# A change to a kernel

A Trainium2 kernel in raw Bass for eight cores. Each change is traced through the code before it is run; then its result is given, and at the end why.

## The inputs

From the reference program:

~~~python
kernel_name = 'mk_sandwich_d1_jaxref_1024_6fd208'
def setup_inputs(seed: int = 0):
    np.random.seed(seed)
    _w = jnp.asarray
    def _L0_attn_setup():
        import jax, jax.numpy as jnp
        import numpy as np
        _DENSE_LOCAL_W = 32
        _DYADIC = [48, 64, 96, 128, 192, 256, 384, 512, 768, 1024, 1536]
        OFFSETS = sorted(set(range(_DENSE_LOCAL_W + 1)) | set(_DYADIC))
        B, N, D, H = (2, 4096, 1024, 16)
        HD = D // H
        NEG = -1e+30
        def _shift(t, o):
            if o == 0:
                return t
            n = t.shape[2]
            return jnp.pad(t, ((0, 0), (0, 0), (o, 0), (0, 0)))[:, :, :n]
        key = jax.random.key(seed)
        ks = jax.random.split(key, 9)
        alphas = jnp.linspace(0.2, 2.0, H)
        delta = jnp.log1p(jnp.asarray(OFFSETS, dtype=jnp.float32))
        pos_bias = -delta[:, None] * alphas[None, :]
        return {'x': jax.random.normal(ks[0], (B, N, D), jnp.float32), 'qkv_w': jax.random.normal(ks[1], (3 * D, D), jnp.float32) * 0.02, 'qkv_b': jax.random.normal(ks[2], (3 * D,), jnp.float32) * 0.01, 'out_w': jax.random.normal(ks[3], (D, D), jnp.float32) * 0.02, 'out_b': jnp.zeros((D,), jnp.float32), 'gate_w': jax.random.normal(ks[4], (D, D), jnp.float32) * 0.02, 'gate_b': jnp.zeros((D,), jnp.float32), 'pos_bias': pos_bias, 'scale_embed': jax.random.normal(ks[5], (len(OFFSETS), HD), jnp.float32) * 0.02, 'if_gain': 1.0 + jax.random.normal(ks[6], (H,), jnp.float32) * 0.05}
    _L0_attn_in = _L0_attn_setup()
    def _L0_ffn_setup():
        import jax, jax.numpy as jnp
        import numpy as np
        OUT_FEATURES = 512
        IN_FEATURES = 512
        def _unfold_tt(G1, G2):
            W = jnp.einsum('abcd,cefg->abefdg', G1, G2)
            return W.reshape(OUT_FEATURES, IN_FEATURES)
        key = jax.random.key(seed)
        ks = jax.random.split(key, 5)
        std = np.sqrt(2.0 / IN_FEATURES).astype(np.float32)
        x = jax.random.normal(ks[0], (8, 4096, 2 * IN_FEATURES), dtype=jnp.float32)
        G1_R = jax.random.uniform(ks[1], (1, 32, 4, 32), jnp.float32, -std, std)
        G2_R = jax.random.uniform(ks[2], (4, 16, 1, 16), jnp.float32, -std, std)
        G1_I = jax.random.uniform(ks[3], (1, 32, 4, 32), jnp.float32, -std, std)
        G2_I = jax.random.uniform(ks[4], (4, 16, 1, 16), jnp.float32, -std, std)
        bias_real = jnp.zeros((OUT_FEATURES,), jnp.float32)
        bias_imag = jnp.zeros((OUT_FEATURES,), jnp.float32)
        return {'x': x, 'G1_R': G1_R, 'G2_R': G2_R, 'G1_I': G1_I, 'G2_I': G2_I, 'bias_real': bias_real, 'bias_imag': bias_imag}
    _L0_ffn_in = _L0_ffn_setup()
    _d = {
        "L0_attn_x": _L0_attn_in["x"],
        "L0_attn_qkv_w": _L0_attn_in["qkv_w"],
        "L0_attn_qkv_b": _L0_attn_in["qkv_b"],
        "L0_attn_out_w": _L0_attn_in["out_w"],
        "L0_attn_out_b": _L0_attn_in["out_b"],
        "L0_attn_gate_w": _L0_attn_in["gate_w"],
        "L0_attn_gate_b": _L0_attn_in["gate_b"],
        "L0_attn_pos_bias": _L0_attn_in["pos_bias"],
        "L0_attn_scale_embed": _L0_attn_in["scale_embed"],
        "L0_attn_if_gain": _L0_attn_in["if_gain"],
        "L0_ffn_G1_R": _L0_ffn_in["G1_R"],
        "L0_ffn_G2_R": _L0_ffn_in["G2_R"],
        "L0_ffn_G1_I": _L0_ffn_in["G1_I"],
        "L0_ffn_G2_I": _L0_ffn_in["G2_I"],
        "L0_ffn_bias_real": _L0_ffn_in["bias_real"],
        "L0_ffn_bias_imag": _L0_ffn_in["bias_imag"],
    }
    _x0 = _d["L0_attn_x"]
    _d["L0_attn_x"] = jax.random.normal(jax.random.fold_in(jax.random.key(seed), 1), (2, 8192, 1024), dtype=_x0.dtype)
    del _x0
    return _d
~~~

## The kernel

This version passes the check below.

~~~python
import contextlib
from collections import defaultdict
import numpy as np
import concourse.bass as bass
import concourse.mybir as mybir
from concourse.bass_utils import run_bass_kernel_spmd
F32 = mybir.dt.float32
F16 = mybir.dt.float16
AF = mybir.ActivationFunctionType
ALU = mybir.AluOpType
AX = mybir.AxisListType
B, N, D, H, HD = 2, 8192, 1024, 16, 64
TOK, HALO, TOT = 2048, 1536, 3584
NG = TOT // 512
NQ = TOK // 128
NU = 16
DENSE = list(range(33))
DYAD = [48, 64, 96, 128, 192, 256, 384, 512, 768, 1024, 1536]
OIDX = {o: i for i, o in enumerate(DENSE + DYAD)}
SLOT_OFF = [32 - s for s in range(33)] + [48] + \
           [256, 192, 128, 64] + [1536, 1024, 512] + [384, 96] + [768]
NS = len(SLOT_OFF)
CGROUPS = [(34, 4, 40, 2), (38, 3, 0, 16), (41, 2, 36, 9), (43, 1, 24, 1)]
LRUN, CRUN = 49, 47
WK = 112
ROW = H * WK
SKEW = ROW + 16
PIMG = 128 * 29696
NEG = -30000.0
CC = 48 + 128 + NS
ENGINES = ("sync", "tensor", "vector", "scalar", "gpsimd")
class Queues:
    def __init__(self):
        self.q = {e: [] for e in ENGINES}
        self.count = defaultdict(int)
    def op(self, eng, fn, *waits, done=True):
        tok = None
        if done:
            self.count[eng] += 1
            tok = (eng, self.count[eng])
        self.q[eng].append((fn, waits, tok, 1))
        return tok
    def dma(self, eng, slot, out, in_, *waits):
        self.count[slot] += 16
        tok = (slot, self.count[slot])
        self.q[eng].append((lambda e: e.dma_start(out=out, in_=in_), waits, tok, 16))
        return tok
    def emit(self, nc, stack):
        sems = {s: stack.enter_context(nc.semaphore("s_" + s)) for s in self.count}
        with nc.Block() as block:
            for eng in ENGINES:
                def body(e, ops=self.q[eng]):
                    seen = {}
                    for fn, waits, tok, amount in ops:
                        for w in waits:
                            if w is not None and seen.get(w[0], 0) < w[1]:
                                e.wait_ge(sems[w[0]], w[1])
                                seen[w[0]] = w[1]
                        if fn is None:
                            continue
                        ins = fn(e)
                        if tok is not None:
                            ins.then_inc(sems[tok[0]], amount)
                on_engine(block, eng)(body)
def on_engine(block, eng):
    return {"sync": block.sync, "tensor": block.tensor, "vector": block.vector,
            "scalar": block.scalar, "gpsimd": block.gpsimd}[eng]
def sv(h, off, *dims, p0=0, np_=128):
    pitch = h.shape[1]
    return bass.AP(h, p0 * pitch + off, [[pitch, np_]] + [list(d) for d in dims])
def build_program():
    nc = bass.Bass("TRN2", target_bir_lowering=False)
    t = {}
    def din(name, shape, dtype=F32):
        t[name] = nc.dram_tensor(name, shape, dtype, kind="ExternalInput")
    def dint(name, shape, dtype=F16):
        t[name] = nc.dram_tensor(name, shape, dtype, kind="Internal")
    din("xs", [TOT, D])
    for w in ("wk", "wq", "wg"):
        din(w, [4, 128, 2048])
    din("wv", [2, 128, 4096])
    din("wo", [128, 8192])
    din("consts", [128, CC])
    din("ob2", [2, D]); din("fb2", [2, D])
    din("pbm", [NU, 128, H * NS], F16)
    din("g1", [2, 4, 128, 128]); din("g2", [2, 128, 64])
    t["out"] = nc.dram_tensor("out", [TOK, D], F32, kind="ExternalOutput")
    dint("vimg", [TOT * D])
    dint("simg", [NQ * 128 * SKEW + 1024])
    dint("cimg", [NU * 128 * ROW + 1024])
    dint("plimg", [PIMG])
    dint("pcimg", [PIMG])
    dint("wbimg", [128 * 8192])
    es = contextlib.ExitStack()
    qs_ = Queues()
    op, dma = qs_.op, qs_.dma
    def sb(name, cols, dtype=F16):
        return es.enter_context(nc.sbuf_tensor(name, [128, cols], dtype))
    rk = sb("rk", 8 * TOT)
    rq = sb("rq", 8 * TOK)
    ry = sb("ry", 5 * 4096)
    rw0, rw1, rw2 = sb("rw0", 8192), sb("rw1", 8192), sb("rw2", 8192)
    rx = sb("rx", 3 * 1024, F32)
    rt = sb("rt", 2 * 1024)
    rv = sb("rv", 2 * 1024)
    rs = sb("rs", 2 * ROW)
    idb = sb("idb", 128)
    seb = sb("seb", NS)
    sel = sb("sel", 128)
    cst = sb("cst", CC, F32)
    zt = sb("zt", 1024)
    stt_ = sb("stt", 96, F32)
    smx = sb("smx", 48, F32)
    ps = es.enter_context(nc.psum_tensor("ps", [128, 4096], F32))
    ph = ps.bitcast(F16)
    kbc, qbc, gbc, vbc, hifg = (cst[:, 8 * i:8 * i + 8] for i in range(5))
    epsc = stt_[:, 95:96]
    bank = [None] * 8
    cl = dma("scalar", "cl", cst[:], t["consts"].ap())
    z0 = op("gpsimd", lambda e: e.memset(zt[:], 0.0))
    eps = op("vector", lambda e: e.memset(epsc, 1e-5))
    op("scalar", lambda e: e.activation(stt_[:, 94:95], epsc, AF.Sqrt), eps)
    def constants():
        op("vector", lambda e: e.tensor_copy(idb[:], cst[:, 48:176]), cl)
        op("vector", lambda e: e.tensor_scalar(seb[:], cst[:, 176:176 + NS], 8.0, None, ALU.mult))
        op("vector", lambda e: e.tensor_scalar(qbc, qbc, 0.125, None, ALU.mult))
        op("vector", lambda e: e.tensor_scalar(gbc, gbc, 0.5, None, ALU.mult))
        return op("vector", lambda e: e.tensor_scalar(hifg, hifg, 0.5, None, ALU.mult))
    xtok, xfree = {}, {}
    XB = [rx[:, i * 1024:(i + 1) * 1024] for i in range(3)] + [rv.bitcast(F32)[:, 0:1024]]
    XB += [rw1.bitcast(F32)[:, i * 1024:(i + 1) * 1024] for i in range(4)]
    def xr(tt):
        return XB[tt] if tt < 8 else XB[tt % 4]
    def x_load(tt):
        if tt < NG * 4:
            i = tt if tt < 8 else tt % 4
            xtok[tt] = dma("sync", f"xa{i}", xr(tt),
                           bass.AP(t["xs"], tt * 128 * D, [[D, 128], [1, D]]), xfree.get(tt))
    wkt, wqt, gts = {}, {}, []
    for i in range(8):
        x_load(i)
    def w_load(dst, name, n, *waits):
        c = 8192 // n
        return {i: dma("gpsimd", f"{name}{i}", dst[:, i * c:(i + 1) * c], t[name].ap()[i], *waits) for i in range(n)}
    def w_part(dst, name, i, *waits):
        return dma("gpsimd", f"{name}{i}", dst[:, i * 2048:(i + 1) * 2048], t[name].ap()[i], *waits)
    rqf = rq.bitcast(F32)
    GOFF = [oc * 1024 + 256 for oc in (5, 4)]
    wkt[0] = w_part(rw0, "wk", 0, xtok[0])
    wkt[1] = w_part(rw0, "wk", 1, xtok[2])
    wkt[2] = w_part(rw0, "wk", 2)
    wkt[3] = w_part(rw0, "wk", 3)
    def g_load(ri, *waits):
        gts.append((dma("gpsimd", f"ga{ri}", sv(rqf, GOFF[ri], [128, 4], [1, 128]),
                        bass.AP(t["g1"], ri * 4 * 128 * 128, [[128, 128], [128 * 128, 4], [1, 128]]), *waits),
                    dma("gpsimd", f"gb{ri}", sv(rqf, GOFF[ri] + 512, [1, 64]), t["g2"].ap()[ri])))
    for ri in range(2):
        g_load(ri)
    zeros = []
    for name in ("plimg", "pcimg"):
        o = 0
        while o < PIMG:
            n = min(128 * 4096, PIMG - o) // 128
            zeros.append((name, o, n))
            o += 128 * n
    zl = [None]
    def zero_fill(tok):
        if zeros:
            name, o, n = zeros.pop(0)
            src = sv(zt, 0, [0, n // 1024], [1, 1024])
            zl[0] = dma("scalar", "zero", bass.AP(t[name], o, [[n, 128], [1, n]]), src, z0, tok)
    AOFF, TOFF = 7 * 1024 + 256, 6 * 1024 + 256
    acc, tmp = sv(rqf, AOFF, [1, 512]), sv(rqf, TOFF, [1, 512])
    accw, tmpw = sv(rqf, AOFF, [16, 32], [1, 16]), sv(rqf, TOFF, [16, 32], [1, 16])
    W16 = [sv(rq, 2 * o + 1024, [1, 512]) for o in (AOFF, TOFF)]
    wst = {"tok": None, "free": [None, None], "n": 0}
    def w_step(k):
        ri, ic = k // 4, k % 4
        go, tk = GOFF[ri], wst["tok"]
        for c in range(4):
            a = sv(rqf, go + ic * 128 + c * 32, [1, 32], [0, 16])
            b = sv(rqf, go + 512 + c * 16, [0, 32], [1, 16])
            dst = accw if c == 0 else tmpw
            tk = op("gpsimd", lambda e, o_=dst, a_=a, b_=b: e.tensor_tensor(o_, a_, b_, ALU.mult), *gts[ri], tk)
            if c:
                tk = op("gpsimd", lambda e: e.tensor_tensor(acc, acc, tmp, ALU.add), tk)
        outs = [(1.0, [(ic, 0), (4 + ic, 1)])] if ri == 0 else \
               [(1.0, [(ic, 1)]), (-1.0, [(4 + ic, 0)])]
        last = tk
        for sign, places in outs:
            i = wst["n"] % 2
            wst["n"] += 1
            tk = op("gpsimd", lambda e, g=sign, w=W16[i]: e.tensor_scalar(w, acc, g, 0.0, ALU.mult, ALU.add),
                    last, wst["free"][i])
            for icg, oh in places:
                wst["free"][i] = dma("gpsimd", f"wb{i}", bass.AP(
                    t["wbimg"], icg * 1024 + oh * 512, [[8192, 128], [1, 512]]), W16[i], tk)
        wst["tok"] = tk
    y1t_tok, y1t_free = {}, [None, None]
    y1tok = {}
    trfree = [None]
    ysl = [(rw2, 0), (rw2, 4096)] + [(ry, i * 4096) for i in range(5)]
    def stats(src0, src1, base, *waits):
        st = [stt_[:, base:base + 6], stt_[:, base + 6:base + 12]]
        op("vector", lambda e: e.bn_stats(st[0], src0), *waits, done=False)
        b1 = op("vector", lambda e: e.bn_stats(st[1], src1))
        a = op("vector", lambda e: e.bn_aggr(stt_[:, base + 12:base + 14], stt_[:, base:base + 12]), b1)
        return a
    def ln_1(tt):
        x = xr(tt)
        base = (tt % 2) * 16
        a = stats(x[:, 0:512], x[:, 512:1024], base, xtok[tt])
        return op("scalar", lambda e: e.activation(stt_[:, base + 14:base + 15], stt_[:, base + 13:base + 14],
                                                   AF.Sqrt, bias=epsc), a, y1t_tok.get(tt - 2))
    def ln_2(tt, sq):
        x = xr(tt)
        y = rt[:, (tt % 2) * 1024:(tt % 2 + 1) * 1024]
        base = (tt % 2) * 16
        rstd, nmr, mean = (stt_[:, base + k:base + k + 1] for k in (14, 15, 12))
        r = op("vector", lambda e: e.reciprocal(rstd, rstd), sq)
        m = op("vector", lambda e: e.tensor_scalar(nmr, mean, rstd, -1.0, ALU.mult, ALU.mult), r)
        n = op("scalar", lambda e: e.activation(y, x, AF.Identity, bias=nmr, scale=rstd), m, y1t_free[tt % 2])
        y1t_tok[tt] = n
        nxt = tt + 8 if tt < 4 else tt + 4
        if nxt >= 8 and not 4 <= tt < 8:
            xfree[nxt] = n
            x_load(nxt)
    def ln_3(tt):
        g = tt // 4
        y = rt[:, (tt % 2) * 1024:(tt % 2 + 1) * 1024]
        for c in range(8):
            tp = op("tensor", lambda e, c=c: e.transpose(ph[:, 3 * 1024 + c * 128:3 * 1024 + (c + 1) * 128],
                                                         y[:, c * 128:(c + 1) * 128], idb[:]),
                    y1t_tok[tt], trfree[0], cc, done=(c == 7))
        y1t_free[tt % 2] = tp
        yt, yo = ysl[g]
        dst = sv(yt, yo + (tt % 4) * 128, [512, 8], [1, 128])
        src = sv(ph, 3 * 1024, [128, 8], [1, 128])
        trfree[0] = op("vector", lambda e: e.tensor_copy(dst, src), tp)
        y1tok[tt] = trfree[0]
    pjn, pjbanks = [0], [3]
    kev, qev = {}, {}
    vst = [None, None]
    vtok = {}
    def pj_bank():
        b = pjn[0] % pjbanks[0]
        pjn[0] += 1
        return b
    def fm_chunk(w, wt, g, oc, evict):
        b = pj_bank()
        yt, yo = ysl[g]
        for ic in range(8):
            wof = (oc // 2) * 2048 + ic * 256 + (oc % 2) * 128
            mm = op("tensor", lambda e, ic=ic, wof=wof: e.matmul(
                ps[:, b * 512:(b + 1) * 512], w[:, wof:wof + 128],
                yt[:, yo + ic * 512:yo + (ic + 1) * 512], start=(ic == 0), stop=(ic == 7)),
                wt[oc // 2], bank[b], *(y1tok[4 * g + j] for j in range(4)), done=(ic == 7))
        bank[b] = evict(ps[:, b * 512:(b + 1) * 512], mm)
        return mm
    def k_chunk(g, oc):
        def ev(src, mm):
            kev[g, oc] = op("scalar", lambda e: e.activation(
                rk[:, oc * TOT + g * 512:oc * TOT + (g + 1) * 512], src, AF.Identity, bias=kbc[:, oc:oc + 1]), mm, cc)
            return kev[g, oc]
        return fm_chunk(rw0, wkt, g, oc, ev)
    def q_chunk(g, oc):
        def ev(src, mm):
            qev[g, oc] = op("scalar", lambda e: e.activation(
                rq[:, oc * TOK + (g - 3) * 512:oc * TOK + (g - 2) * 512], src, AF.Identity,
                bias=qbc[:, oc:oc + 1], scale=0.125), mm, cc, *((wst["tok"], *wst["free"]) if g >= 4 else ()))
            return qev[g, oc]
        return fm_chunk(rw1, wqt, g, oc, ev)
    def v_chunk(tt, half, eng):
        g, s = tt // 4, tt % 2
        b = pj_bank()
        src = ps[:, b * 512:(b + 1) * 512]
        for ic in range(8):
            yt, yo = ysl[g]
            yo += ic * 512 + (tt % 4) * 128
            mm = op("tensor", lambda e, ic=ic, yo=yo: e.matmul(
                src, yt[:, yo:yo + 128], rw0[:, half * 4096 + ic * 512:half * 4096 + (ic + 1) * 512],
                start=(ic == 0), stop=(ic == 7)), wvt[half], bank[b], y1tok[tt], done=(ic == 7))
        dst = rv[:, s * 1024 + half * 512:s * 1024 + (half + 1) * 512]
        if eng == "scalar":
            bank[b] = op("scalar", lambda e: e.copy(dst, src), mm, vst[s])
        else:
            bank[b] = op("vector", lambda e: e.tensor_copy(dst, src), mm, vst[s])
        vtok[tt, half] = bank[b]
        if half == 1:
            vst[s] = dma("scalar", f"v{s}", bass.AP(t["vimg"], tt * 128 * D, [[D, 128], [1, D]]),
                         rv[:, s * 1024:(s + 1) * 1024], vtok[tt, 0], vtok[tt, 1])
            vdone[tt] = vst[s]
        return mm
    vdone, wvt = {}, {}
    qkn, rsn = [0], [0]
    rsfree = [None, None]
    sdone, cdone = {}, {}
    rstok = {}
    def qk_pair():
        b = 4 + 2 * (qkn[0] % 2)
        qkn[0] += 1
        return b
    def evict(eng, dst, src, *waits):
        if eng == "scalar":
            return op("scalar", lambda e: e.copy(dst, src), *waits)
        return op(eng, lambda e: e.tensor_copy(dst, src), *waits)
    def s_chunk(b, slot, c8, eng, mm):
        dst = sv(rs, slot * ROW + c8 * 8, [16, WK], [2, 4], [1, 2])
        src = sv(ps, b * 512, [1, WK], [WK, 4], [512, 2])
        bank[b] = bank[b + 1] = evict(eng, dst, src, mm, rsfree[slot])
        return bank[b]
    def local_chunk(qt, c8, eng):
        slot = (rsn[0] // 2) % 2
        rsn[0] += 1
        b = qk_pair()
        g = 3 + qt // 4
        n0 = qt * 128
        for hpl in range(4):
            hp = 4 * c8 + hpl
            for hb in range(2):
                for r in range(2):
                    mm = op("tensor", lambda e, hp=hp, hpl=hpl, hb=hb, r=r: e.matmul(
                        ps[hb * 64:(hb + 1) * 64, (b + r) * 512 + hpl * WK:(b + r) * 512 + (hpl + 1) * WK],
                        rq[r * 64:(r + 1) * 64, hp * TOK + n0 + hb * 64:hp * TOK + n0 + hb * 64 + 64],
                        rk[r * 64:(r + 1) * 64, hp * TOT + HALO + n0 + hb * 64 - 48:
                           hp * TOT + HALO + n0 + hb * 64 + 64],
                        start=True, stop=True, tile_position=(r * 64, hb * 64)),
                        bank[b], bank[b + 1], kev[g, hp], qev[g, hp], done=(hpl == 3 and hb == 1 and r == 1))
        rstok[c8] = s_chunk(b, slot, c8, eng, mm)
        if c8 == 1:
            for hb in range(2):
                rsfree[slot] = dma("sync", f"s{slot}",
                                   bass.AP(t["simg"], (qt * 128 + hb * 64) * SKEW, [[ROW, 64], [1, ROW]]),
                                   rs[hb * 64:(hb + 1) * 64, slot * ROW:(slot + 1) * ROW], rstok[0], rstok[1])
            sdone[qt] = rsfree[slot]
    sq = {}
    for i in range(6):
        if i < 5:
            sq[i] = ln_1(i)
        if i == 1:
            cc = constants()
        if 1 <= i < 5:
            ln_2(i - 1, sq[i - 1])
        if i >= 2:
            ln_3(i - 2)
    work = []
    for g in range(NG):
        work += [(k_chunk, g, oc) for oc in range(8)]
        if g >= 3:
            work += [(q_chunk, g, oc) for oc in range(8)]
    qk = []
    for n, (chunk, g, oc) in enumerate(work):
        tt = 4 + n // 2
        if n % 2 == 0:
            if n and tt - 1 < NG * 4:
                ln_3(tt - 1)
            if tt < NG * 4:
                ln_2(tt, sq[tt])
        elif tt + 1 < NG * 4:
            sq[tt + 1] = ln_1(tt + 1)
        mm = chunk(g, oc)
        if n % 4 == 3:
            k = n // 4
            if k < 8:
                w_step(k)
            if 1 <= k < 5:
                wqt[k - 1] = w_part(rw1, "wq", k - 1, mm, y1t_tok[3 + k])
            if k >= 3:
                zero_fill(mm)
        if chunk is k_chunk:
            lastk = mm
        elif oc == 7:
            qk += [(qt, c8) for qt in range((g - 3) * 4, (g - 2) * 4) for c8 in range(2)]
        if n % 2 == 1 and qk:
            local_chunk(*qk.pop(0), "vector")
    lastq = mm
    assert not zeros
    vst[0] = vst[1] = y1t_tok[NG * 4 - 1]
    wvt.update(w_load(rw0, "wv", 2, lastk))
    wgt = {}
    LB = [rw1[:, i * 784:(i + 1) * 784] for i in range(2)]
    CB = [rw1[:, 1568 + i * 752:1568 + (i + 1) * 752] for i in range(2)]
    PM = [rw1[:, 3072 + i * 704:3072 + (i + 1) * 704] for i in range(2)]
    PP = [rw1[:, 4480 + i * 704:4480 + (i + 1) * 704] for i in range(2)]
    QS = [rw1[:, 5888 + i * 704:5888 + (i + 1) * 704] for i in range(3)] + \
         [rt[:, i * 704:(i + 1) * 704] for i in range(2)] + [rx.bitcast(F16)[:, 4864:4864 + 704]]
    TB = [rx[:, i * 704:(i + 1) * 704] for i in range(2)]
    TH = [rx[:, 2048 + i * 512:2048 + (i + 1) * 512] for i in range(2)]
    NQS = len(QS)
    qsfree = [lastq] * NQS
    qstok = {}
    s1done, pdone, scat = {}, {}, {}
    gath = {}
    def coarse_qk(u, c8):
        slot = (rsn[0] // 2) % 2
        rsn[0] += 1
        b = qk_pair()
        for hpl in range(4):
            hp = 4 * c8 + hpl
            for k in range(2):
                for r in range(2):
                    mm = op("tensor", lambda e, hp=hp, hpl=hpl, k=k, r=r: e.matmul(
                        ps[k * 64:(k + 1) * 64, (b + r) * 512 + hpl * WK:(b + r) * 512 + (hpl + 1) * WK],
                        sv(rq, hp * TOK + 2 * u + k, [32, 64], p0=r * 64, np_=64),
                        sv(rk, hp * TOT + 2 * u + k, [32, WK], p0=r * 64, np_=64),
                        start=True, stop=True, tile_position=(r * 64, k * 64)),
                        bank[b], bank[b + 1], kev[6, 7], qev[6, 7], done=(hpl == 3 and k == 1 and r == 1))
        rstok[c8] = s_chunk(b, slot, c8, "scalar", mm)
        if c8 == 1:
            rsfree[slot] = dma("scalar", f"s{slot}", bass.AP(t["cimg"], u * 128 * ROW, [[ROW, 128], [1, ROW]]),
                               rs[:, slot * ROW:(slot + 1) * ROW], rstok[0], rstok[1])
            cdone[u] = rsfree[slot]
        return mm
    def coarse_qs(u):
        b = qk_pair()
        for hp in range(8):
            for k in range(2):
                for r in range(2):
                    mm = op("tensor", lambda e, hp=hp, k=k, r=r: e.matmul(
                        ps[k * 64:(k + 1) * 64, (b + r) * 512 + hp * NS:(b + r) * 512 + (hp + 1) * NS],
                        sv(rq, hp * TOK + 2 * u + k, [32, 64], p0=r * 64, np_=64),
                        seb[r * 64:(r + 1) * 64, :], start=True, stop=True, tile_position=(r * 64, k * 64)),
                        bank[b], bank[b + 1], cc, done=(hp == 7 and k == 1 and r == 1))
        s = u % NQS
        dst = sv(QS[s].tensor, QS[s].offset, [NS, 2], [2 * NS, 8], [1, NS])
        src = sv(ps, b * 512, [512, 2], [NS, 8], [1, NS])
        bank[b] = bank[b + 1] = qstok[u] = evict("scalar", dst, src, mm, qsfree[s])
        return mm
    def gather(v):
        s = v % 2
        for k in range(2):
            gl = dma("gpsimd", f"gl{s}",
                     sv(rw1, s * 784, [1, 16 * LRUN], p0=k * 64, np_=64),
                     bass.AP(t["simg"], (2 * v + k) * SKEW, [[32 * SKEW, 64], [1, 16 * LRUN]]),
                     *(sdone[q] for q in range(NQ)), s1done.get(v - 2), lastq)
        for k in range(2):
            gc = dma("gpsimd", f"gc{s}",
                     sv(rw1, 1568 + s * 752, [1, 16 * CRUN], p0=k * 64, np_=64),
                     bass.AP(t["cimg"], (2 * v + k) * 64 * ROW, [[SKEW, 64], [1, 16 * CRUN]]),
                     cdone[v], s1done.get(v - 2))
        gp = dma("gpsimd", f"gp{s}", PM[s], t["pbm"].ap()[v], s1done.get(v - 2), lastq)
        gath[v] = (gl, gc, gp)
    mxd, Zd, rzd = (smx[:, 16 * i:16 * i + 16] for i in range(3))
    expt = {}
    def softmax_a(v):
        s = v % 2
        L, C, T, Q = LB[s], CB[s], TB[s], QS[v % NQS]
        T3 = T.rearrange("p (h s) -> p h s", h=16)
        gl, gc, gp = gath[v]
        def logits(slot0, n, src, first):
            o_ = sv(rx, T.offset + slot0, [NS, 16], [1, n])
            q_ = sv(Q.tensor, Q.offset + slot0, [NS, 16], [1, n])
            return op("vector", lambda e: e.scalar_tensor_tensor(o_, q_, 1.0, src, ALU.add, ALU.mult),
                      *first)
        w = (gl, gc, qstok[v], pdone.get(v - 2))
        logits(0, 33, sv(rw1, L.offset + 16 * 16, [1, 16], [16, 33]), w)
        logits(33, 1, sv(rw1, L.offset, [1, 16], [16, 1]), ())
        for s0, n, p0, st in CGROUPS:
            a = logits(s0, n, sv(rw1, C.offset + p0 * 16, [1, 16], [st * 16, n]), ())
        qsfree[v % NQS] = a
        s1done[v] = op("vector", lambda e: e.tensor_tensor(T, T, PM[s], ALU.add), a, gp)
        m = op("vector", lambda e: e.tensor_reduce(mxd, T3, AX.X, ALU.max), s1done[v])
        mb = sv(smx, 0, [1, 16], [0, NS])
        d = op("vector", lambda e: e.tensor_tensor(T3, T3, mb, ALU.subtract), m)
        expt[v] = op("scalar", lambda e: e.activation(T, T, AF.Exp), d)
    def softmax_b(v):
        P_, T = PP[v % 2], TB[v % 2]
        T3 = T.rearrange("p (h s) -> p h s", h=16)
        z = op("vector", lambda e: e.tensor_reduce(Zd, T3, AX.X, ALU.add), expt[v])
        rz = op("vector", lambda e: e.reciprocal(rzd, Zd), z)
        po = P_.rearrange("p (s h) -> p s h", h=16)
        ti = sv(rx, T.offset, [1, NS], [NS, 16])
        rb = sv(smx, 32, [0, NS], [1, 16])
        pdone[v] = op("vector", lambda e: e.tensor_tensor(po, ti, rb, ALU.mult), rz, scat.get(v - 2))
    def scatter(v):
        P_ = PP[v % 2]
        sem = f"sc{v % 2}"
        for k in range(2):
            c = 2 * v + k
            dma("sync", sem, bass.AP(t["plimg"], c * SKEW + 256, [[32 * SKEW, 64], [1, 528]]),
                P_[k * 64:(k + 1) * 64, 0:528], pdone[v], zl[0])
            dma("sync", sem, bass.AP(t["plimg"], c * SKEW, [[32 * SKEW, 64], [1, 16]]),
                P_[k * 64:(k + 1) * 64, 528:544])
        for s0, n, p0, st in CGROUPS:
            scat[v] = dma("sync", sem,
                          bass.AP(t["pcimg"], v * 128 * SKEW + p0 * 16, [[SKEW, 128], [st * 16, n], [1, 16]]),
                          P_[:, s0 * 16:(s0 + n) * 16].rearrange("p (s h) -> p s h", h=16))
    CF = 0
    PR = [16384 + i * ROW for i in range(2)]
    PH = 16384 + 2 * ROW
    VB = [16384 + 3 * ROW + i * 2048 for i in range(3)]
    PT = [rv, rs]
    prfree, vbfree, ptfree, phfree = [()] * 2, [None] * 3, [None] * 2, [None] * 2
    raw, vld, pcp, ptt = {}, {}, {}, {}
    def raw_load(U, *waits):
        s, kind, idx = U % 2, "cl"[U // NU], U % NU
        img = t["plimg"] if kind == "l" else t["pcimg"]
        for half in range(2):
            raw[U] = dma("sync", f"bp{s}", sv(rk, PR[s], [1, ROW], p0=half * 64, np_=64),
                         bass.AP(img, (idx * 128 + half * 64) * SKEW, [[ROW, 64], [1, ROW]]), *prfree[s], *waits)
    def v_load(U):
        s, kind, idx = U % 3, "cl"[U // NU], U % NU
        for half in range(2):
            if kind == "l":
                src = bass.AP(t["vimg"], (HALO + idx * 128 + half * 64 - 48) * D, [[D, WK], [1, D]])
            else:
                src = bass.AP(t["vimg"], (2 * idx + half) * D, [[32 * D, WK], [1, D]])
            vld[U] = dma("sync", f"bv{s}", sv(rk, VB[s] + half * 1024, [1, 1024], np_=WK), src, vbfree[s],
                         *(vdone[tt] for tt in range(NG * 4)))
    def p_sort(U, hh, eng):
        dst = sv(rk, PH + hh * 8 * WK, [WK, 8], [1, WK])
        src = sv(rk, PR[U % 2] + hh * 8, [1, 8], [16, WK])
        pcp[U, hh] = evict(eng, dst, src, raw[U], phfree[hh])
        if hh == 1:
            prfree[U % 2] = (pcp[U, 0], pcp[U, 1])
    def p_turn(U, hh, b, eng):
        for h in range(8):
            tp = op("tensor", lambda e, h=h: e.transpose(
                bass.AP(ph, b * 1024 + h * 128, [[8192, WK], [1, 128]]),
                sv(rk, PH + (hh * 8 + h) * WK, [1, WK]), idb[:]), pcp[U, hh], bank[b], done=(h == 7))
        phfree[hh] = tp
        bank[b] = ptt[U, hh] = evict(eng, PT[U % 2][0:WK, hh * 1024:(hh + 1) * 1024],
                                     bass.AP(ph, b * 1024, [[8192, WK], [1, 1024]]), tp, ptfree[U % 2])
    def pv_unit(U, b):
        s = U % 3
        if U >= NU:
            for q in range(2):
                op("tensor", lambda e, q=q: e.matmul(
                    sv(ps, (b + q) * 512, [128, 4], [1, 32], [32, 4]), idb[:],
                    sv(rk, CF + 4 * q * TOK + 4 * (U - NU), [TOK, 4], [64, 32], [1, 4]), start=True, stop=False),
                    cpart[NU - 1], bank[b], bank[b + 1], done=False)
        for half in range(2):
            for hp in range(8):
                for r in range(2):
                    h = 2 * hp + r
                    mm = op("tensor", lambda e, h=h, hp=hp, r=r, half=half: e.matmul(
                        ps[r * 64:(r + 1) * 64, b * 512 + hp * 128 + half * 64:b * 512 + hp * 128 + half * 64 + 64],
                        sv(rk, VB[s] + half * 1024 + h * 64, [1, 64], np_=WK),
                        PT[U % 2][0:WK, h * 128 + half * 64:h * 128 + half * 64 + 64],
                        start=(U < NU), stop=(U < NU or (half == 1 and hp % 4 == 3)), tile_position=(0, r * 64)),
                        ptt[U, 0], ptt[U, 1], vld[U], bank[b], bank[b + 1], done=(hp == 7 and r == 1))
        vbfree[s] = ptfree[U % 2] = mm
        return mm
    def class_turn(U):
        b = qk_pair()
        p_turn(U, 0, b, "scalar")
        p_turn(U, 1, b + 1, "scalar")
    def class_sort(U):
        p_sort(U, 0, "vector")
        p_sort(U, 1, "vector")
    cpart = {}
    def class_pv(u):
        b = qk_pair()
        mm = pv_unit(u, b)
        src = sv(ps, b * 512, [128, 8], [1, 128])
        dst = sv(rk, CF + u * 128, [TOK, 8], [1, 128])
        bv = sv(cst, 24, [1, 8], [0, 128])
        cpart[u] = bank[b] = bank[b + 1] = op(
            "vector", lambda e: e.tensor_tensor(dst, src, bv, ALU.add), mm, lastqk)
    gslot = {3: 0, 4: 1, 5: 2, 6: 3}
    gtok, thfree, gn = {}, [None, None], [0]
    def g_chunk(g, oc):
        s = gn[0] % 2
        gn[0] += 1
        def ev(src, mm):
            th = op("scalar", lambda e: e.activation(TH[s], src, AF.Tanh, bias=gbc[:, oc:oc + 1], scale=0.5),
                    mm, thfree[s])
            dst = ry[:, gslot[g] * 4096 + oc * 512:gslot[g] * 4096 + (oc + 1) * 512]
            gtok[g, oc] = thfree[s] = op("gpsimd", lambda e: e.tensor_scalar(
                dst, TH[s], hifg[:, oc:oc + 1], hifg[:, oc:oc + 1], ALU.mult, ALU.add), th, gfree[g])
            return th
        return fm_chunk(rw2, wgt, g, oc, ev)
    XS = [rqf[:, 4096 + i * 1024:4096 + (i + 1) * 1024] for i in range(4)]
    obr, fbr = rt[:, 0:1024], rt[:, 1024:2048]
    brt = []
    def bias_rows():
        hi = rs[0:2, 2048:3072]
        z = op("gpsimd", lambda e: e.memset(rt[:], 0.0), rsfree[0], rsfree[1], qsfree[3], qsfree[4])
        a = op("gpsimd", lambda e: e.memset(sel[:], 0.0))
        a = op("gpsimd", lambda e: e.memset(sel[0:2, :], 1.0), a)
        for i, (nm, dst) in enumerate((("ob2", obr), ("fb2", fbr))):
            b = XS[i][0:2, :]
            ld = dma("gpsimd", f"br{i}", b, t[nm].ap(), lastqk)
            a = op("gpsimd", lambda e, b=b: e.tensor_copy(hi, b), ld, a)
            a = op("gpsimd", lambda e, b=b, d_=dst[0:2, :]: e.tensor_tensor(d_, b, hi, ALU.subtract), a, z)
            a = op("gpsimd", lambda e, d_=dst[0:1, :]: e.tensor_copy(d_, hi[0:1, :]), a)
        brt.append(a)
    gfree = {}
    lastqk = None
    wbl = wol = None
    gwork = [(g, oc) for g in range(3, NG) for oc in range(8)]
    def g_next(n):
        for _ in range(n):
            if gwork:
                g, oc = gwork.pop(0)
                mm = g_chunk(g, oc)
                if oc == 7:
                    gfree[g + 1] = mm
    wbig, wo_ = rw0, rq
    vwork = [(tt, half) for tt in range(NG * 4) for half in range(2)]
    bank_v, y01free = [None], []
    def v_next(n):
        for _ in range(n):
            if vwork:
                tt, half = vwork.pop(0)
                mm = v_chunk(tt, half, "scalar")
                if (tt, half) == (7, 1):
                    y01free.append(mm)
                if (tt, half) == (11, 1):
                    gfree[3] = mm
                bank_v[0] = mm
    while qk:
        local_chunk(*qk.pop(0), "vector")
        v_next(1)
    NB = 35
    for s in range(NB):
        if s < 16:
            coarse_qk(s, 0)
            v_next(1)
            coarse_qk(s, 1)
            v_next(1)
        if s < 16:
            if s >= 2:
                softmax_a(s - 2)
            lastqk = coarse_qs(s)
            if s >= 2:
                v_next(1)
            if s in (4, 6, 8, 10):
                wgt[s // 2 - 2] = w_part(rw2, "wg", s // 2 - 2, *y01free)
        elif s < 19:
            if s == 16:
                v_next(len(vwork))
                prfree[0] = prfree[1] = (lastqk,)
                vbfree[0] = vbfree[1] = vbfree[2] = lastqk
                phfree[0] = phfree[1] = lastqk
                thfree[0] = thfree[1] = qsfree[5]
                ptfree[0], ptfree[1] = vst[0], rsfree[0]
                for u in range(2):
                    raw_load(u, scat[u])
                for u in range(3):
                    v_load(u)
            g_next(2)
            if s < 18:
                softmax_a(s - 2)
            softmax_b(s - 3)
            scatter(s - 3)
            g_next(2 if s < 18 else 1)
            for i in range((s - 16) * 3, min((s - 15) * 3, 8)):
                wol = dma("gpsimd", "wol", wo_[:, i * 1024:(i + 1) * 1024],
                          bass.AP(t["wo"], i * 1024, [[8192, 128], [1, 1024]]), lastqk)
        else:
            w = s - 19
            if w == 0:
                op("scalar", None, vst[0], vst[1], rsfree[0], rsfree[1], done=False)
                op("vector", None, vst[0], vst[1], rsfree[0], rsfree[1], done=False)
                class_sort(0)
                raw_load(2, scat[2])
                class_turn(0)
                class_sort(1)
            U = w + 3
            raw_load(U, *((scat[U],) if U < NU else (scat[v] for v in range(NU))))
            if w < 13:
                g_next(1)
            class_turn(w + 1)
            class_sort(w + 2)
            class_pv(w)
            v_load(U)
            if w in (12, 13):
                wbl = dma("gpsimd", "wbl", wbig[:, (w - 12) * 4096:(w - 11) * 4096],
                          bass.AP(t["wbimg"], (w - 12) * 4096, [[8192, 128], [1, 4096]]),
                          bank_v[0], wst["free"][0], wst["free"][1])
        if s + 1 - 2 in range(NU):
            gather(s - 1)
        if s < 16 and s - 3 in range(NU):
            softmax_b(s - 3)
            scatter(s - 3)
        if s == 24:
            bias_rows()
    smlast = pdone[NU - 1]
    FO = [rx[:, i * 1024:(i + 1) * 1024] for i in range(2)]
    GA = [rw1[:, (2 + i) * 1024:(3 + i) * 1024] for i in range(2)]
    X2 = [rw1[:, (4 + i) * 1024:(5 + i) * 1024] for i in range(2)]
    XT = [rw1[:, (6 + i) * 1024:(7 + i) * 1024] for i in range(2)]
    xsl, xsfree = {}, [brt[0]] * 4
    odone = []
    pvm, gat, opm, x1t, c1t, x2t, x2f, ffm, aggt, xtt = ({} for _ in range(10))
    def sc(i, n=1):
        return stt_[:, i:i + n]
    def x_again(tt):
        if tt < NQ:
            xsl[tt] = dma("sync", f"xs{tt % 4}", XS[tt % 4],
                          bass.AP(t["xs"], (HALO + tt * 128) * D, [[D, 128], [1, D]]), xsfree[tt % 4])
    opb, ffb = {}, {}
    pjn[0], pjbanks[0] = 0, 4
    def d_pv(tt):
        pvm[tt] = pv_unit(NU + tt, 5)
    def d_gate(tt):
        g = 3 + tt // 4
        src = sv(ps, 5 * 512, [128, 8], [1, 128])
        gsrc = sv(ry, gslot[g] * 4096 + (tt % 4) * 128, [512, 8], [1, 128])
        go = GA[tt % 2].rearrange("p (a n) -> p a n", a=8)
        bank[5] = bank[6] = gat[tt] = op("vector", lambda e: e.tensor_tensor(go, src, gsrc, ALU.mult),
                                         pvm[tt], gtok[g, 7], opm.get(tt - 2), smlast)
    def proj(src, w, wrow, half, *waits):
        b = pj_bank()
        dst = ps[:, b * 512:(b + 1) * 512]
        op("tensor", lambda e: e.matmul(dst, sel[:], wrow[:, half * 512:(half + 1) * 512], start=True, stop=False),
           bank[b], brt[0], *waits, done=False)
        for ic in range(8):
            mm = op("tensor", lambda e, ic=ic: e.matmul(
                dst, src[:, ic * 128:(ic + 1) * 128], w[:, ic * 1024 + half * 512:ic * 1024 + (half + 1) * 512],
                start=False, stop=(ic == 7)), done=(ic == 7))
        return b, mm
    def d_op(tt, half):
        opb[tt, half], opm[tt] = proj(GA[tt % 2], wo_, obr, half, gat[tt], wol)
    def d_ln(tt):
        X = XS[tt % 4]
        src = [ps[:, opb[tt, h] * 512:(opb[tt, h] + 1) * 512] for h in range(2)]
        Xh = [X[:, h * 512:(h + 1) * 512] for h in range(2)]
        a = stats(src[0], src[1], 0, opm[tt])
        q = op("scalar", lambda e: e.activation(sc(14), sc(13), AF.Sqrt, bias=epsc), a)
        r = op("vector", lambda e: e.reciprocal(sc(14), sc(14)), q)
        c1 = sc(80 + tt % 4)
        for h in range(2):
            x1t[tt] = bank[opb[tt, h]] = op("vector", lambda e, h=h: e.scalar_tensor_tensor(
                Xh[h], src[h], sc(14), Xh[h], ALU.mult, ALU.add), r, xsl[tt])
        op("vector", lambda e: e.tensor_tensor(c1, sc(12), sc(14), ALU.mult), done=False)
        a = stats(Xh[0], Xh[1], 16, x1t[tt])
        q = op("scalar", lambda e: e.activation(sc(30), sc(29), AF.Sqrt, bias=epsc), a)
        r = op("vector", lambda e: e.reciprocal(sc(30), sc(30)), q)
        m = op("vector", lambda e: e.tensor_scalar(sc(31), sc(28), sc(30), -1.0, ALU.mult, ALU.mult), r)
        x2t[tt] = op("scalar", lambda e: e.activation(X2[tt % 2], X, AF.Identity, bias=sc(31), scale=sc(30)),
                     m, x2f.get(tt - 2))
    def d_tr(tt):
        for c in range(8):
            tp = op("tensor", lambda e, c=c: e.transpose(ph[:, 7 * 1024 + c * 128:7 * 1024 + (c + 1) * 128],
                                                         X2[tt % 2][:, c * 128:(c + 1) * 128], idb[:]),
                    x2t[tt], bank[7], done=(c == 7))
        x2f[tt] = tp
        bank[7] = xtt[tt] = op("scalar", lambda e: e.copy(XT[tt % 2], ph[:, 7168:8192]), tp, ffm.get(tt - 2))
    def d_ffn(tt):
        for half in range(2):
            ffb[tt, half], ffm[tt] = proj(XT[tt % 2], wbig, fbr, half, xtt[tt], wbl)
    def ff_src(tt):
        return [ps[:, ffb[tt, h] * 512:(ffb[tt, h] + 1) * 512] for h in range(2)]
    def d_fin1(tt):
        src = ff_src(tt)
        a = stats(src[0], src[1], 32, ffm[tt])
        aggt[tt] = op("scalar", lambda e: e.activation(sc(46), sc(45), AF.Sqrt, bias=epsc), a)
    def d_fin2(tt):
        r = op("vector", lambda e: e.reciprocal(sc(46), sc(46)), aggt[tt])
        m = op("vector", lambda e: e.scalar_tensor_tensor(
            sc(47), sc(44), sc(46), sc(80 + tt % 4), ALU.mult, ALU.add), r)
        m = op("vector", lambda e: e.tensor_scalar(sc(47), sc(47), -1.0, None, ALU.mult), m)
        fom[tt] = m
    def d_fo(tt):
        src, m = ff_src(tt), fom[tt]
        for h in range(2):
            fo = FO[tt % 2][:, h * 512:(h + 1) * 512]
            fot[tt] = bank[ffb[tt, h]] = op(
                "scalar", lambda e, fo=fo, h=h: e.activation(fo, src[h], AF.Identity, bias=sc(47), scale=sc(46)),
                m, fofree[tt % 2])
    fofree, fot, fom = [pdone[NU - 1]] * 2, {}, {}
    def d_out(tt):
        X = XS[tt % 4]
        a = op("gpsimd" if tt < NQ - 2 else "vector",
               lambda e: e.tensor_tensor(X, X, FO[tt % 2], ALU.add), fot[tt], x2t[tt])
        fofree[tt % 2] = a
        xsfree[tt % 4] = dma("sync", f"o{tt % 4}", bass.AP(t["out"], tt * 128 * D, [[D, 128], [1, D]]), X, a)
        odone.append(xsfree[tt % 4])
    bank[3] = trfree[0]
    for tt in range(4):
        x_again(tt)
    for s in range(NQ + 4):
        old, tr, pj = (s - 3 if 0 <= s - 3 < NQ else None, s - 2 if 0 <= s - 2 < NQ else None,
                       s - 1 if 0 <= s - 1 < NQ else None)
        if s + 3 < NQ:
            raw_load(NU + s + 3)
        if s + 1 < NQ:
            p_turn(NU + s + 1, 0, 4, "scalar")
        if s + 2 < NQ:
            p_sort(NU + s + 2, 0, "gpsimd")
        if old is not None:
            d_fin1(old)
        if s < NQ:
            d_pv(s)
            if s + 3 < NQ:
                v_load(NU + s + 3)
        if old is not None:
            d_fin2(old)
        if s < NQ:
            d_gate(s)
        if pj is not None:
            d_op(pj, 0)
        if tr is not None:
            d_tr(tr)
        if s + 1 < NQ:
            p_turn(NU + s + 1, 1, 4, "scalar")
        if s + 2 < NQ:
            p_sort(NU + s + 2, 1, "gpsimd")
        if old is not None:
            d_fo(old)
        if pj is not None:
            d_op(pj, 1)
        if pj is not None:
            d_ln(pj)
        g_next(3)
        if tr is not None:
            d_ffn(tr)
        if old is not None:
            d_out(old)
        if s >= 3:
            x_again(s + 1)
    op("sync", None, *odone[-4:], done=False)
    with nc.allow_non_contiguous_dma(reason="skewed rows"):
        qs_.emit(nc, es)
    es.close()
    return nc
def _g1(g1):
    g1 = np.asarray(g1, np.float32).reshape(32, 4, 32)
    p = np.arange(128)
    out = np.empty((4, 128, 4, 32), np.float32)
    for c in range(4):
        for ic in range(4):
            out[ic, :, c, :] = g1[:, c, ic * 8 + p // 16].T
    return out.reshape(4, 128, 128)
def _g2(g2):
    g2 = np.asarray(g2, np.float32).reshape(4, 16, 16)
    p = np.arange(128)
    out = np.empty((128, 4, 16), np.float32)
    for c in range(4):
        out[:, c, :] = g2[c, :, p % 16]
    return out.reshape(128, 64)
def _wchunks(wT, n):
    w = wT.reshape(8, 128, n, 1024 // n)
    return np.ascontiguousarray(w.transpose(2, 1, 0, 3).reshape(n, 128, 8192 // n))
def _cols(v):
    return np.ascontiguousarray(np.asarray(v, np.float32).reshape(8, 128).T)
def _build_inputs(ins):
    x = np.asarray(ins["L0_attn_x"], np.float32)
    qkv = np.asarray(ins["L0_attn_qkv_w"], np.float32)
    qkvb = np.asarray(ins["L0_attn_qkv_b"], np.float32)
    se = np.asarray(ins["L0_attn_scale_embed"], np.float32)
    pb = np.asarray(ins["L0_attn_pos_bias"], np.float32)
    sidx = [OIDX[o] for o in SLOT_OFF]
    seT = np.ascontiguousarray(se[sidx].T)
    fb = np.concatenate([np.asarray(ins["L0_ffn_bias_real"], np.float32),
                         np.asarray(ins["L0_ffn_bias_imag"], np.float32)])
    ob = np.asarray(ins["L0_attn_out_b"], np.float32)
    woT = np.asarray(ins["L0_attn_out_w"], np.float32).T
    consts = np.zeros((128, CC), np.float32)
    for i, v in enumerate((qkvb[1024:2048], qkvb[0:1024], ins["L0_attn_gate_b"], qkvb[2048:3072],
                           np.repeat(np.asarray(ins["L0_attn_if_gain"], np.float32), HD))):
        consts[:, 8 * i:8 * i + 8] = _cols(v)
    consts[0, 41] = 1.0
    consts[:, 48:176] = np.eye(128, dtype=np.float32)
    consts[:, 176:] = np.concatenate([seT, seT], axis=0)
    common = dict(
        wq=_wchunks(qkv[0:1024].T, 4), wk=_wchunks(qkv[1024:2048].T, 4),
        wv=_wchunks(qkv[2048:3072].T, 2), wg=_wchunks(np.asarray(ins["L0_attn_gate_w"], np.float32).T, 4),
        wo=np.ascontiguousarray(woT.reshape(8, 128, 1024).transpose(1, 0, 2).reshape(128, 8192)),
        ob2=np.stack([ob, ob]), fb2=np.stack([fb, fb]), consts=consts,
        g1=np.stack([_g1(ins["L0_ffn_G1_R"]), _g1(ins["L0_ffn_G1_I"])]),
        g2=np.stack([_g2(ins["L0_ffn_G2_R"]), _g2(ins["L0_ffn_G2_I"])]),
    )
    tok = (32 * np.arange(64)[None, None, :] + 2 * np.arange(NU)[:, None, None]
           + np.arange(2)[None, :, None]).reshape(NU, 128)
    in_maps = []
    for core in range(8):
        b, qq = core // 4, core % 4
        s0 = qq * TOK
        xs = np.zeros((TOT, D), np.float32)
        src = x[b, max(s0 - HALO, 0): s0 + TOK]
        xs[TOT - src.shape[0]:] = src
        pbm = np.empty((NU, 128, H, NS), np.float32)
        for s, o in enumerate(SLOT_OFF):
            ok = (s0 + tok) >= o
            pbm[:, :, :, s] = np.where(ok[:, :, None], pb[OIDX[o]][None, None, :], NEG)
        in_maps.append(dict(common, xs=xs, pbm=pbm.reshape(NU, 128, H * NS).astype(np.float16)))
    return in_maps
_prog_cache = {}
def kernel(**inputs):
    in_maps = _build_inputs(inputs)
    if "nc" not in _prog_cache:
        _prog_cache["nc"] = build_program()
    nc = _prog_cache["nc"]
    res = run_bass_kernel_spmd(nc, in_maps, core_ids=list(range(8)))
    out = np.empty((B, N, D), np.float32)
    for core in range(8):
        b, qq = core // 4, core % 4
        out[b, qq * TOK:(qq + 1) * TOK] = res.results[core]["out"]
    return out
~~~

## The check

Each version is built for the chip and then run in the instruction-level simulator with its race detector on. The run must end, and the outputs must be finite and agree with the reference within bounds. A version can fail by a data race, a semaphore race, a deadlock, NaN or inf, wrong values, a read of memory that it has not written, or a refusal by the build. The simulator fills memory that was never written with NaN and refuses most reads of bytes that still belong to an earlier tile.

## Change 1, to the kernel above

~~~diff
--- before.py
+++ after.py
@@ -200,10 +200,10 @@
     y1tok = {}
     trfree = [None]
     ysl = [(rw2, 0), (rw2, 4096)] + [(ry, i * 4096) for i in range(5)]
-    def stats(src0, src1, base, *waits):
+    def stats(src0, src1, base, *waits, second=None):
         st = [stt_[:, base:base + 6], stt_[:, base + 6:base + 12]]
         op("vector", lambda e: e.bn_stats(st[0], src0), *waits, done=False)
-        b1 = op("vector", lambda e: e.bn_stats(st[1], src1))
+        b1 = op("vector", lambda e: e.bn_stats(st[1], src1), second)
         a = op("vector", lambda e: e.bn_aggr(stt_[:, base + 12:base + 14], stt_[:, base:base + 12]), b1)
         return a
     def ln_1(tt):
@@ -690,7 +690,7 @@
         if tt < NQ:
             xsl[tt] = dma("sync", f"xs{tt % 4}", XS[tt % 4],
                           bass.AP(t["xs"], (HALO + tt * 128) * D, [[D, 128], [1, D]]), xsfree[tt % 4])
-    opb, ffb = {}, {}
+    opb, ffb, oph, trq = {}, {}, {}, {}
     pjn[0], pjbanks[0] = 0, 4
     def d_pv(tt):
         pvm[tt] = pv_unit(NU + tt, 5)
@@ -701,7 +701,7 @@
         go = GA[tt % 2].rearrange("p (a n) -> p a n", a=8)
         bank[5] = bank[6] = gat[tt] = op("vector", lambda e: e.tensor_tensor(go, src, gsrc, ALU.mult),
                                          pvm[tt], gtok[g, 7], opm.get(tt - 2), smlast)
-    def proj(src, w, wrow, half, *waits):
+    def proj(src, w, wrow, half, *waits, late=None):
         b = pj_bank()
         dst = ps[:, b * 512:(b + 1) * 512]
         op("tensor", lambda e: e.matmul(dst, sel[:], wrow[:, half * 512:(half + 1) * 512], start=True, stop=False),
@@ -709,15 +709,16 @@
         for ic in range(8):
             mm = op("tensor", lambda e, ic=ic: e.matmul(
                 dst, src[:, ic * 128:(ic + 1) * 128], w[:, ic * 1024 + half * 512:ic * 1024 + (half + 1) * 512],
-                start=False, stop=(ic == 7)), done=(ic == 7))
+                start=False, stop=(ic == 7)), late if ic == 4 else None, done=(ic == 7))
         return b, mm
     def d_op(tt, half):
         opb[tt, half], opm[tt] = proj(GA[tt % 2], wo_, obr, half, gat[tt], wol)
+        oph[tt, half] = opm[tt]
     def d_ln(tt):
         X = XS[tt % 4]
         src = [ps[:, opb[tt, h] * 512:(opb[tt, h] + 1) * 512] for h in range(2)]
         Xh = [X[:, h * 512:(h + 1) * 512] for h in range(2)]
-        a = stats(src[0], src[1], 0, opm[tt])
+        a = stats(src[0], src[1], 0, oph[tt, 0], second=oph[tt, 1])
         q = op("scalar", lambda e: e.activation(sc(14), sc(13), AF.Sqrt, bias=epsc), a)
         r = op("vector", lambda e: e.reciprocal(sc(14), sc(14)), q)
         c1 = sc(80 + tt % 4)
@@ -732,15 +733,21 @@
         x2t[tt] = op("scalar", lambda e: e.activation(X2[tt % 2], X, AF.Identity, bias=sc(31), scale=sc(30)),
                      m, x2f.get(tt - 2))
     def d_tr(tt):
-        for c in range(8):
-            tp = op("tensor", lambda e, c=c: e.transpose(ph[:, 7 * 1024 + c * 128:7 * 1024 + (c + 1) * 128],
-                                                         X2[tt % 2][:, c * 128:(c + 1) * 128], idb[:]),
-                    x2t[tt], bank[7], done=(c == 7))
+        for q in range(2):
+            for c in range(4 * q, 4 * q + 4):
+                tp = op("tensor", lambda e, c=c: e.transpose(ph[:, 7 * 1024 + c * 128:7 * 1024 + (c + 1) * 128],
+                                                             X2[tt % 2][:, c * 128:(c + 1) * 128], idb[:]),
+                        x2t[tt], bank[7], done=(c % 4 == 3))
+            trq[tt, q] = tp
         x2f[tt] = tp
-        bank[7] = xtt[tt] = op("scalar", lambda e: e.copy(XT[tt % 2], ph[:, 7168:8192]), tp, ffm.get(tt - 2))
+        for q in range(2):
+            xtt[tt, q] = op("scalar", lambda e, q=q: e.copy(
+                XT[tt % 2][:, q * 512:(q + 1) * 512], ph[:, 7168 + q * 512:7168 + (q + 1) * 512]),
+                trq[tt, q], brt[0], ffm.get(tt - 2))
+        bank[7] = xtt[tt, 1]
     def d_ffn(tt):
         for half in range(2):
-            ffb[tt, half], ffm[tt] = proj(XT[tt % 2], wbig, fbr, half, xtt[tt], wbl)
+            ffb[tt, half], ffm[tt] = proj(XT[tt % 2], wbig, fbr, half, xtt[tt, 0], wbl, late=xtt[tt, 1])
     def ff_src(tt):
         return [ps[:, ffb[tt, h] * 512:(ffb[tt, h] + 1) * 512] for h in range(2)]
     def d_fin1(tt):
@@ -790,18 +797,17 @@
             d_fin2(old)
         if s < NQ:
             d_gate(s)
+        if old is not None:
+            d_fo(old)
         if pj is not None:
             d_op(pj, 0)
+            d_op(pj, 1)
         if tr is not None:
             d_tr(tr)
         if s + 1 < NQ:
             p_turn(NU + s + 1, 1, 4, "scalar")
         if s + 2 < NQ:
             p_sort(NU + s + 2, 1, "gpsimd")
-        if old is not None:
-            d_fo(old)
-        if pj is not None:
-            d_op(pj, 1)
         if pj is not None:
             d_ln(pj)
         g_next(3)
~~~

### Trace

1. The diff, in order.
- `stats`: new keyword `second`, put as a wait on the second `bn_stats`.
- `opb, ffb, oph, trq`: two new Python dicts.
- `proj`: new keyword `late`, a wait on the matmul with `ic == 4`.
- `d_op`: also stores `oph[tt, half]`.
- `d_ln`: the first `bn_stats` waits `oph[tt, 0]`, the second `oph[tt, 1]`.
- `d_tr`: eight transposes into bank 7 become two groups of four with a token each (`trq`); the single ACT copy becomes two copies of 512 columns, each also waiting on `brt[0]`.
- `d_ffn`: waits `xtt[tt, 0]` first, and `late=xtt[tt, 1]`.
- Main loop: `d_fo(old)` and `d_op(pj, 1)` move up to surround `d_op(pj, 0)`, before `d_tr`.

2. `stats`. Calls from `ln_1`, the second call in `d_ln` and `d_fin1` leave `second=None`, and `emit` skips a None wait. In `d_ln`, half 0 lies in bank `opb[tt,0]` and half 1 in another bank. At s=3, pj=2, `pj_bank` gives banks 2 and 3. While DVE reads bank 2, PE may still be writing bank 3: different banks. `bn_stats` on bank 3 waits `oph[tt, 1]`, the last matmul there. The later `scalar_tensor_tensor` reads come after that on DVE. This closes.

3. `proj` with `late`. `src[:, ic * 128:...]` for ic 0..3 reads XT columns 0..511, written by copy q=0; ic 4..7 reads 512..1023, written by q=1. The first sel matmul carries `xtt[tt, 0]`, ic=4 carries `xtt[tt, 1]`. In `d_op`, `late` is None. No matmul reads an unwritten half. For half 1 of the projection the waits are already met.

4. Does the `d_fo` move upset bank rotation? The `pj_bank` call order within a step is still op 0, op 1, g chunks, ffn pair. Of 32 g chunks, 11 go at s=16..18 of the earlier loop and 13 at w=0..12, leaving 8: three at s=0 (banks 0,1,2), three at s=1 and two at s=2. At s=1 op takes 3,0 and g takes 1,2,3. At s=2 op takes 0,1, g takes 2,3, ffn(0) takes 0,1. From s=3 on, op takes 2,3 and ffn 0,1. At s=3 `d_fo(0)` sets `bank[0]`, `bank[1]` before `d_ffn(1)` uses them. At s=17 there is no pj, so ffn(15) takes 2,3, whose tokens are `x1t[15]`. This rotation holds.

5. `d_fo` operands: sc(46) and sc(47) come from `d_fin2(old)`, and `fom[tt]` is waited on. The next step's DVE rewrite of sc(47) sits behind `aggt`, a later ACT op than `d_fo`. ACT is strict FIFO, and the count of the later op covers the earlier. FO slot reuse still waits `fofree`.

6. Deadlock from the new order? At middle step s=8: PE queue holds p_turn(9,0), pv(8), op(7,0), op(7,1), transposes(6), p_turn(9,1), ffn(6). Op(7,*) need `gat[7]` from the prior step and `x1t[6]`, also prior. Transposes need `x2t[6]`, prior. ACT holds evict, Sqrt(5), fo(5), copies(6), evict, then the Sqrts and the Identity of `d_ln(7)`. DVE holds fin1(5), fin2(5), gate(8), ln(7). Copies need `ffm[4]`, prior. Every edge points to an earlier item, so there is no cycle. At s=18 and 19 only old remains; fo's inputs come from ffn(14) and ffn(15).

7. `brt[0]` on the copies is set at s == 24 of the earlier loop, before this phase, so it exists and its GpSimd ops precede. XT sits at rw1 columns 6144..8191; the QS readers there finished before `smlast`, which `d_gate` waits, and the chain to `x2t` passes it.

8. `d_tr`, bank 7. PE issues c=0..3 into `ph` columns 7168..7679, token `trq[tt,0]`, then at once c=4..7 into 7680..8191, token `trq[tt,1]`. One bank is 1024 fp16 columns (2 KiB), so both groups are in bank 7, all 128 partitions. ACT copy q=0 reads 7168..7679 waiting on `trq[tt, 0]`, `brt[0]`, `ffm.get(tt-2)`. Do any of these order it against transposes 4..7? `trq[tt, 0]` fires when c=3 completes; `ffm[tt-2]` is older.

9. The other direction: the q=1 transposes carry `x2t[tt], bank[7]`, but `bank[7]` is reassigned only after both copies are queued, so its value is still `xtt[tt-1, 1]` (or None at tt=0). Nothing makes c=4 wait for copy q=0. For tt=0 at s=2, and for every later tt, ACT can read bank 7 while PE writes bank 7. The old code had a single copy behind c=7, hence no overlap.

10. Are the addresses disjoint enough to be harmless? Bytes do not overlap: 0..1023 against 1024..2047, and the 2-byte pairs stay aligned. But the Trainium skill's PSUM page says a TensorE write and a ScalarE read in one bank and quadrant at once raise `PSUM_COLLISION`, even at disjoint columns, with no arbitration; a guard must be by bank. The q=0 wake-up arrives just as PE streams c=4..7, though ACT may be held up by `d_fo`. The kernel elsewhere guards by whole bank: `ln_3` and `p_turn` have one eviction after the last transpose, and `d_gate` one read after both banks finish.

11. Weaving `x2f[tt] = tp` (c=7) and `bank[7] = xtt[tt, 1]`: ACT order makes the second copy cover the first, so the next tile's transposes and the X2 rewrite are safe.

12. Weighing: banks 0..3, the dicts, waits and queue order hold. The one fault is the unordered pair in bank 7: copy q=0 against transposes c=4..7, from the first trip of `d_tr`. Values would otherwise be right, so the expected failure is a PSUM bank conflict reported as a race; the remaining doubt is whether a checker looks at banks or only at bytes.

Verdict before the run: it fails with a data race (chance of passing: 27 in 100).

### Result

The version failed with a data race.

~~~text
PsumBankConflict: PSUM bank conflict (core 0): Activation READ(ps) and the earlier PE WRITE(ps) both use PSUM bank 7, partitions 0-31, and nothing orders them: the earlier instruction is PE instruction #4122 and engine Activation is only synchronized with PE instructions through #4118.
Prior Instruction I-5083 :  PE Matmult out=[dt.float16@ps_set+8064:[[8192, 128], [1, 128]]] in=[dt.float16@idb_set:[[128, 128], [1, 128]], dt.float16@rw1_set+4992:[[8192, 128], [1, 128]]] start_tensor_calc=True stop_tensor_calc=True is_transpose=True tile_size=(128, 128) tile_position=(0, 0)  update:S[s_tensor]++1
Current Instruction I-8958 : ACT TensorCopy out=[dt.float16@rw1_set+6144:[[8192, 128], [1, 512]]] in=[dt.float16@ps_set+7168:[[8192, 128], [1, 512]]]  update:S[s_scalar]++1
  F
~~~

## Trying a fix

Step 8 found this. ACT's ps_set+7168 read of 512 columns is copy q=0; PE's ps_set+8064 write is transpose c=7. The q=0 wait reaches only #4118, four before #4122. A repair needs both bank 7 copies behind c=7; banks 0..6 are already in use.

~~~diff
--- before.py
+++ after.py
@@ -744,5 +744,5 @@
             xtt[tt, q] = op("scalar", lambda e, q=q: e.copy(
                 XT[tt % 2][:, q * 512:(q + 1) * 512], ph[:, 7168 + q * 512:7168 + (q + 1) * 512]),
-                trq[tt, q], brt[0], ffm.get(tt - 2))
+                trq[tt, 1], brt[0], ffm.get(tt - 2))
         bank[7] = xtt[tt, 1]
     def d_ffn(tt):
~~~

Both copies now wait for c=7, which covers c=0..6 in PE order, and the next tile's transposes still wait for the second copy. The two-copy handoff through xtt and late stays, as do the split statistics and the moved calls. No edge closes a cycle, since the transposes never wait for their own tile's copies. The statistics split reads a different bank from the one PE fills. The remaining risk is an ordering fault hidden behind the first report. Chance of passing: 92 in 100.

The patched version passed the check.

The pass confirms the cause: with both copies behind c=7 no bank conflict is left, and no further fault shows; the patched version was not run on a chip. The patch cures the fault by adding the missing order. It gives up the overlap of the q=0 copy with transposes c=4..7. The sentence before the run that a repair needs both copies behind c=7 is too strict: making transpose c=4 wait for the q=0 copy would order the pair as well, but that was not run. The token at c=3, from `done=(c % 4 == 3)` and stored as `trq[tt, 0]`, now serves no wait and could be dropped.

## Why change 1 failed

PSUM must be guarded by bank and quadrant, not by address. The PSUM page of the Trainium skill reports that a TensorE write and a ScalarE read overlapping in one bank and quadrant raise `PSUM_COLLISION` even at disjoint columns, and can give wrong data. Before the change, one copy behind the last transpose protected the bank. A chip would be harmed whenever the two overlap; not run.

The trace in hindsight. The forecast was right, and steps 8 to 10 decided it. The result settles step 12's doubt "whether a checker looks at banks or only at bytes": it looks at banks.

Two side remarks are false. Step 6, "At s=18 and 19 only old remains": `s - 3` is 15 at s=18 and 16 at s=19, which is not below NQ, so s=19 has no tile; old=14 falls at s=17, beside tr=15. Step 9, "(or None at tt=0)": `bank[7]` already holds a token of an earlier eviction, since `qk_pair` hands out banks 6 and 7. Neither bears on the fault. The patched version passed, so the run shows no second fault.

To carry over. When a change splits a PSUM eviction so that a copy starts after part of a group of transposes, check that no later write of the group lies in the same 2 KiB bank and quadrants, even at other columns, unless that write waits for the copy.
